# A change to a kernel

A Trainium2 kernel in raw Bass for eight cores. Each change is traced through the code before it is run; then its result is given, and at the end why.

## The inputs

From the reference program:

~~~python
kernel_name = 'mk_seq_preln_d1_jaxref_2048_64ff3f'
~~~

The reference program's inputs, by name, type and shape, before any split over the cores:

~~~text
L0_attn_x: float32 [2, 4096, 2048]
L0_attn_Wqkv: float32 [2048, 6144]
L0_attn_bqkv: float32 [6144]
L0_attn_Wout: float32 [2048, 2048]
L0_attn_bout: float32 [2048]
L0_attn_slopes: float32 [16]
L0_ffn_w_gate: float32 [2048, 8]
L0_ffn_wi_0: float32 [8, 2048, 1024]
L0_ffn_wi_1: float32 [8, 2048, 1024]
L0_ffn_wo: float32 [8, 1024, 2048]
~~~

## The kernel

This version passes the check below. Parts that the changes do not touch are left out, as marked.

~~~python
import contextlib
import numpy as np
import ml_dtypes
import concourse.bass as bass
import concourse.mybir as mybir
from concourse.bass_utils import run_bass_kernel_spmd
F32 = mybir.dt.float32
BF16 = mybir.dt.bfloat16
U32 = mybir.dt.uint32
AF = mybir.ActivationFunctionType
ALU = mybir.AluOpType
P = 128
NT = 8
NPT = 24
NTT = NPT + NT
H = 16
NPAIR = 8
C = 2048
NCH = 16
NE = 8
M = 1024
NHC = 8
KB = 1024
KiB = 1024
NB = 23
NW = 5
NW2 = 4
NCONV = (NE - 1) * NW * 2
BIG = 20000
NMT = 4
NYB = 3
NCR = 8 + 8 + 64 + 64 + NB + NB + 1 + 1 + 1 + NW
def build_program():
    nc = bass.Bass("TRN2", target_bir_lowering=False)
    stack = contextlib.ExitStack()
    def dram(name, shape, dtype, kind):
        return nc.dram_tensor(name, shape, dtype, kind=kind).ap()
    d_x = dram("xs", [KB, C], F32, "ExternalInput")
    d_xp = dram("xp", [NPT * P, C], F32, "ExternalInput")
    d_wkv = dram("wkv_im", [NPAIR, P, NCH * 512], F32, "ExternalInput")
    d_wq = dram("wq_im", [NPAIR, P, NCH * 256], F32, "ExternalInput")
    d_bkv = dram("bkv_im", [NPAIR, 512], F32, "ExternalInput")
    d_bq = dram("bq_im", [P, H], F32, "ExternalInput")
# ... lines 44 to 48 left out
    d_sq = dram("c_sq", [P, 4 * P], BF16, "ExternalInput")
    d_pts = dram("c_pts", [P, 2 * (NPT + 1)], F32, "ExternalInput")
# ... lines 51 to 57 left out
    d_meta = dram("metad", [NE * KB + NB * P, NMT], F32, "Internal")
    d_wb = dram("wbd", [(NE - 1) * NW * P, 4 * C], BF16, "Internal")
    d_aT = dram("aTd", [NPAIR, P, 2 * KB], BF16, "Internal")
    B = 18 * KiB
    def at(name, shape, dtype, off):
        return nc.alloc_sbuf_tensor_at(name, shape, dtype, offset=B + off)
    s_xT = at("s_xT", [P, NTT * C], BF16, 0)
    s_wkv = at("s_wkv", [P, 2 * NCH * 512], BF16, 128 * KiB)
# ... lines 66 to 71 left out
    s_wgf = at("s_wgf", [P, NCH * NE], F32, 160 * KiB)
    o = 176 * KiB
    def nxt(name, shape, dtype):
        nonlocal o
        h = at(name, shape, dtype, o)
        o += (int(np.prod(shape[1:])) * (2 if dtype == BF16 else 4) + 31) // 32 * 32
        return h
    s_qT = nxt("s_qT", [P, 2 * KB], BF16)
    s_qdT = nxt("s_qdT", [P, 2 * KB], BF16)
    s_sq = nxt("s_sq", [P, 4 * P], BF16)
# ... lines 82 to 86 left out
    s_bq = nxt("s_bq", [P, H], F32)
    s_slo = nxt("s_slo", [P, H], F32)
    s_negs = nxt("s_negs", [P, H], F32)
    s_dcoef = nxt("s_dcoef", [P, H], F32)
    s_pts = nxt("s_pts", [P, 2 * (NPT + 1)], F32)
    s_rs = nxt("s_rs", [P, (NPT + 1) * H], F32)
    NKV = 6
    o_kv = o
    s_kv = nxt("s_kv", [P, NKV * 512], BF16)
    NKP = 4
# ... lines 97 to 101 left out
    s_wg = nxt("s_wg", [P, NCH * NE], BF16)
# ... lines 103 to 120 left out
    def nxr(name, shape, dtype):
        nonlocal r
        h = at(name, shape, dtype, r)
        r += (int(np.prod(shape[1:])) * (2 if dtype == BF16 else 4) + 31) // 32 * 32
        return h
    s_lgt = nxr("s_lgt", [P, NE], F32)
    s_max8 = nxr("s_max8", [P, NE], F32)
    s_idx8 = nxr("s_idx8", [P, NE], U32)
    s_idxf = nxr("s_idxf", [P, 2], F32)
    s_dx = nxr("s_dx", [P, 1], F32)
    s_den = nxr("s_den", [P, 1], F32)
    s_oh = nxr("s_oh", [P, 2 * NE], F32)
    s_ohs = nxr("s_ohs", [P, NE], BF16)
    s_rk = nxr("s_rk", [P, NE], F32)
    s_ohr = nxr("s_ohr", [P, 2 * NE], F32)
    s_pos = nxr("s_pos", [P, 2 * 2], U32)
    s_posf = nxr("s_posf", [P, 2], F32)
    s_meta = nxr("s_meta", [P, 2 * 2 * NMT], F32)
    s_sec = nxr("s_sec", [P, 1], F32)
    s_tok = nxr("s_tok", [P, 2], F32)
    s_carry = nxr("s_carry", [P, NE], F32)
    s_cnt = nxr("s_cnt", [P, NE], F32)
    assert r <= o_bkv + 2 * KiB, r - o_bkv
    s_wo = at("s_wo", [P, 4 * 2 * C], BF16, 0)
    s_xg = at("s_xg", [P, 3 * C], BF16, 32 * KiB)
    s_xgT = at("s_xgT", [P, 2 * C], BF16, 44 * KiB)
    s_silu = at("s_silu", [P, 2 * KB], BF16, 52 * KiB)
# ... lines 148 to 172 left out
    def rtcols(n):
        nonlocal q
        q += n
        return s_rt[:, q - n:q]
    c_iota8, c_e1024, c_thr, c_pre = rtcols(8), rtcols(8), rtcols(64), rtcols(64)
    c_b, c_bp, c_p, c_pw, c_pw2, c_w128 = rtcols(NB), rtcols(NB), rtcols(1), rtcols(1), rtcols(1), rtcols(NW)
    def xr(tt):
        return (s_xr0, s_xr1, s_xr2)[tt % 3]
    def xn(tt):
        return s_xn1 if tt % 2 else s_xn0
    def staged(c):
        return s_st1 if c else s_st0
    def piece(c):
        if c < 4:
            return s_wi[:, c * 4 * C:(c + 1) * 4 * C]
        if c < NW:
            return s_wo[:, 0:4 * C]
        return s_wo[:, (c - 1) * C:c * C]
    def wcount(b, c):
        return 16 * (b + 2) if c < NW else 16 * (b + 1)
    c_ident = s_sq[:, 0:P]
    c_diff = s_sq[:, P:2 * P]
    c_tri = s_sq[:, 2 * P:3 * P]
    c_iota = s_sq[:, 3 * P:4 * P]
    pbs = [stack.enter_context(nc.psum_tensor(f"pb{i}", [P, 512], F32)) for i in range(8)]
    def pbank(i, n=512):
        return pbs[i].ap()[:, 0:n]
    def pbankb(i, n):
        return pbs[i].ap().bitcast(BF16)[:, 0:n]
    def sem(name):
        return stack.enter_context(nc.semaphore(name))
    def semn(name, n=2):
        return [sem(name + str(i)) for i in range(n)]
    d_const, d_wkvl, d_wql, d_bkvl = sem("d_const"), semn("d_wkvl"), sem("d_wql"), sem("d_bkvl")
    d_xl, d_aTo, d_aTl, d_wo2l = semn("d_xl", 3), sem("d_aTo"), sem("d_aTl"), semn("d_wo2l", 16)
    d_boutl, d_xrl, d_x1o, d_xno = sem("d_boutl"), semn("d_xrl", 3), semn("d_x1o", 3), semn("d_xno")
    d_init, d_initp, d_rtl, d_cv, d_ms = sem("d_init"), sem("d_initp"), sem("d_rtl"), semn("d_cv"), semn("d_ms")
    d_mt, d_xg, d_w, d_sc = semn("d_mt", 4), semn("d_xg", 3), semn("d_w", NW + NW2), [semn("d_s" + k, NYB) for k in "ab"]
    a_neg, a_con, a_dec, a_qrow, a_std, a_ln, a_te = (sem(n) for n in ("a_neg", "a_con", "a_dec", "a_qrow", "a_std", "a_ln", "a_te"))
    a_kp, a_kt, a_o, a_q = sem("a_kp"), sem("a_kt"), sem("a_o"), sem("a_q")
    a_dx, a_xt, a_sl, a_y = sem("a_dx"), sem("a_xt"), sem("a_sl"), sem("a_y")
    v_own, v_set, v_rs, v_dec = sem("v_own"), sem("v_set"), sem("v_rs"), sem("v_dec")
    v_agg, v_nmr, v_te, v_kv, v_s, v_sbf = (sem(n) for n in ("v_agg", "v_nmr", "v_te", "v_kv", "v_s", "v_sbf"))
    v_scm, v_qd, v_res, v_mx, v_oh, v_pos = (sem(n) for n in ("v_scm", "v_qd", "v_res", "v_mx", "v_oh", "v_pos"))
    v_pr, v_cp = sem("v_pr"), semn("v_cp")
    v_midx, v_widx, v_xt, v_in, v_it, v_y = (sem(n) for n in ("v_midx", "v_widx", "v_xt", "v_in", "v_it", "v_y"))
    p_tp, p_kv, p_su, p_q, p_kt, p_sc, p_o = (sem(n) for n in ("p_tp", "p_kv", "p_su", "p_q", "p_kt", "p_sc", "p_o"))
    p_op, p_g, p_rk = sem("p_op"), sem("p_g"), sem("p_rk")
    p_xt, p_f1, p_it, p_f2 = sem("p_xt"), sem("p_f1"), sem("p_it"), sem("p_f2")
    g_xb = sem("g_xb")
    def xbuf(n):
        return n % 3 if n <= 26 else (n - 27) % 2
    def xprev(n):
        before = [m for m in range(n) if xbuf(m) == xbuf(n)]
        return before[-1] if before else None
    def xuse(n):
        return len([m for m in range(n + 1) if xbuf(m) == xbuf(n)])
    def xtile(n):
        b = xbuf(n)
        return s_xi2[:, :] if b == 2 else s_xi01[:, b * C:(b + 1) * C]
    def xhat(n):
        return s_xh1 if n % 2 else s_xh0
    def tbank(n):
        if n >= 28:
            return 7, 2
        return (4, 5) if n % 2 else (6, 7)
    def units(p):
        if p == 0:
            seq = []
            for t in range(NTT):
                seq.append(("kv", t))
                if t == 25:
                    seq += [("q", 0), ("q", 1)]
                if t == 29:
                    seq += [("q", 2), ("q", 3)]
            return seq
        return [("q", g) for g in range(4)] + [("kv", t) for t in range(NTT)]
    def slots_after(p, unit):
        kind, i = unit
        if kind == "kv":
            return [(p, i - NPT)] if i >= NPT else []
        return [(p - 1, 8 + i)] if p >= 1 else []
    QBANK = (7, 2, 7, 2)
    def kvstep(p, t):
        return NTT * p + t
    def su(p, t):
        return 31 * p + t
    def kvsl(s, a, b):
        base = (s % NKV) * 512
        return s_kv[:, base + a:base + b]
    def kpsl(m, hh):
        base = (m % NKP) * 256 + hh * P
        return s_kp[:, base:base + P]
    def in_slot(j, lag):
        c = j - lag
        return c if 0 <= c < NT else None
    OPBANK = ((0, 1), (3, 7))
    def sync_program(sp):
        def load_x(n):
            if xprev(n) is not None:
                sp.wait_ge(a_ln, xprev(n) + 1)
            src = d_xp[n * P:(n + 1) * P, :] if n < NPT else d_x[(n - NPT) * P:(n - NPT + 1) * P, :]
            sp.dma_start(out=xtile(n), in_=src).then_inc(d_xl[xbuf(n)], 16)
        load_x(0)
        for dst, src in ((s_sq[:], d_sq), (s_pts[:], d_pts), (s_bq[:], d_bq),
                         (s_slo[:], d_slopes.partition_broadcast(P)), (s_wgf[:], d_wg)):
            sp.dma_start(out=dst, in_=src).then_inc(d_const, 16)
        sp.dma_start(out=s_bkv[:], in_=d_bkv[0:1, :].partition_broadcast(P)).then_inc(d_bkvl, 16)
        for n in range(1, NTT):
            load_x(n)
        sp.dma_start(out=d_y[KB:KB + P, :], in_=d_zero).then_inc(d_init, 16)
        sp.dma_start(out=d_meta, in_=d_minit).then_inc(d_init, 16)
        for p in range(1, NPAIR):
            sp.wait_ge(v_kv, NTT * p)
            sp.dma_start(out=s_bkv[:], in_=d_bkv[p:p + 1, :].partition_broadcast(P)).then_inc(d_bkvl, 16)
            sp.wait_ge(a_o, NT * p)
            sp.dma_start(out=d_aT[p - 1], in_=s_aT[:]).then_inc(d_aTo, 16)
        sp.wait_ge(p_q, 4 * NPAIR)
        sp.dma_start(out=s_bout[:], in_=d_bout.partition_broadcast(P)).then_inc(d_boutl, 16)
        for p in range(NPAIR - 1):
            sp.wait_ge(d_aTo, 16 * (NPAIR - 1))
            sp.wait_ge(p_kv, kvstep(NPAIR - 1, 16 + p) + 1)
            sp.dma_start(out=s_aTr[:, p * 2 * KB:(p + 1) * 2 * KB], in_=d_aT[p]).then_inc(d_aTl, 16)
        def load_xr(tt):
            sp.dma_start(out=xr(tt)[:, :], in_=d_x[tt * P:(tt + 1) * P, :]).then_inc(d_xrl[tt % 3], 16)
        sp.wait_ge(p_kv, NTT * NPAIR)
        load_xr(0)
        load_xr(2)
        sp.wait_ge(v_kv, NTT * NPAIR)
        sp.dma_start(out=s_rt[:], in_=d_rt).then_inc(d_rtl, 16)
        sp.wait_ge(v_scm, NT * NPAIR)
        sp.dma_start(out=s_tri2[:], in_=d_tri).then_inc(d_rtl, 16)
        sp.wait_ge(p_o, NT * NPAIR)
        load_xr(1)
        for tt in range(NT):
            if 1 <= tt <= NT - 3:
                sp.wait_ge(d_x1o[(tt - 1) % 3], 16 * ((tt - 1) // 3 + 1))
                load_xr(tt + 2)
            rows = slice(tt * P, (tt + 1) * P)
            sp.wait_ge(v_res, 2 * (tt + 1))
            sp.dma_start(out=d_y[rows, :], in_=xr(tt)[:, :]).then_inc(d_x1o[tt % 3], 16)
            sp.wait_ge(a_ln, NTT + tt + 1)
            sp.dma_start(out=d_xn[rows, :], in_=xn(tt)[:, :]).then_inc(d_xno[tt % 2], 16)
    def pool_program(po):
        def load_wkv(p):
            if p == 1:
                po.wait_ge(a_ln, NTT)
            elif p >= 2:
                po.wait_ge(p_kv, NTT * (p - 1))
            for hf in range(2):
                dst = s_wkv[:, (p % 2) * 8192 + hf * 4096:(p % 2) * 8192 + (hf + 1) * 4096]
                po.dma_start(out=dst, in_=d_wkv[p, :, hf * 4096:(hf + 1) * 4096]).then_inc(d_wkvl[hf], 16)
        def load_wq(p):
            if p == 0:
                po.wait_ge(v_set, 2)
            else:
                po.wait_ge(p_q, 4 * p)
            po.dma_start(out=s_wq[:], in_=d_wq[p]).then_inc(d_wql, 16)
        def convert(i):
            if i >= 2:
                po.wait_ge(d_cv[i % 2], 16 * (i // 2))
            g, cs = i // 2, slice(i % 2 * 2 * C, (i % 2 + 1) * 2 * C)
            po.dma_start(out=d_wb[g * P:(g + 1) * P, cs], in_=d_wffn[(NW + g) * P:(NW + g + 1) * P, cs]).then_inc(d_cv[i % 2], 16)
        load_wkv(0)
        load_wq(0)
        po.dma_start(out=d_xn[KB:KB + P, :], in_=d_zero).then_inc(d_initp, 16)
        for i in range(6):
            po.wait_ge(a_ln, 8 + 4 * i)
            convert(i)
        load_wkv(1)
        for p in range(1, NPAIR):
            load_wq(p)
            if p >= 2:
                for i in range(11 * p - 16, min(11 * p - 5, NCONV)):
                    convert(i)
            if p + 1 < NPAIR:
                load_wkv(p + 1)
        for h in range(H):
            po.wait_ge(p_kv, kvstep(NPAIR - 1, h) + 1)
            po.dma_start(out=s_wo2[:, h * C:(h + 1) * C], in_=d_wout[h * P:(h + 1) * P, :]).then_inc(d_wo2l[h], 16)
        po.wait_ge(p_kv, NTT * NPAIR)
        def load_first(c):
            if c < NW:
                for hf in range(2):
                    cs = slice(hf * 2 * C, (hf + 1) * 2 * C)
                    po.dma_start(out=piece(c)[:, cs], in_=d_wffn[c * P:(c + 1) * P, cs]).then_inc(d_w[c], 16)
            else:
                po.dma_start(out=piece(c), in_=d_wo32[(c - NW) * P:(c - NW + 1) * P, :]).then_inc(d_w[c], 16)
        def scatter_meta(tt):
            par = tt % 2
            po.wait_ge(v_pos, tt + 1)
            for k in range(2):
                po.indirect_dma_start(
                    d_meta, bass.IndirectOffsetOnAxis(ap=s_pos[:, 2 * par + k:2 * par + k + 1], axis=0),
                    s_meta[:, NMT * (2 * par + k):NMT * (2 * par + k + 1)], None).then_inc(d_ms[par], 16)
        def add_bout(tt):
            po.wait_ge(d_xrl[tt % 3], 16 * (tt // 3 + 1))
            po.tensor_tensor(xr(tt)[:, :], xr(tt)[:, :], s_bout[:], ALU.add).then_inc(g_xb, 1)
        for c in range(3):
            load_first(c)
        po.wait_ge(d_boutl, 16)
        po.wait_ge(d_init, 32)
        po.wait_ge(d_initp, 16)
        for tt in range(NT):
# ... lines 377 to 381 left out
        po.wait_ge(d_x1o[0], 48)
        po.wait_ge(a_ln, NTT + 7)
        load_first(3)
        scatter_meta(NT - 2)
        scatter_meta(NT - 1)
        def gather_meta(b):
            po.indirect_dma_start(s_mt[:, NMT * b:NMT * (b + 1)], None, d_meta,
                                  bass.IndirectOffsetOnAxis(ap=s_midx[:, b:b + 1], axis=0)).then_inc(d_mt[b % 4], 16)
        def tokens(b, col=0):
            return bass.IndirectOffsetOnAxis(ap=s_mt[:].bitcast(U32)[:, NMT * b + col:NMT * b + col + 1], axis=0)
        def gather_x(b):
            po.wait_ge(d_mt[b % 4], 16 * (b // 4 + 1))
            if b >= 3:
                po.wait_ge(p_xt, 2 * (b - 2))
            po.indirect_dma_start(s_xg[:, (b % 3) * C:(b % 3 + 1) * C], None, d_xn, tokens(b),
                                  bounds_check=last_tok if b >= 3 else last_x, oob_is_err=False).then_inc(d_xg[b % 3], 16)
        def gather_w2(b, i):
            po.indirect_dma_start(piece(NW + i), None, d_wo32,
                                  bass.IndirectOffsetOnAxis(ap=s_widx2[:, b * NW2 + i:b * NW2 + i + 1], axis=0),
                                  bounds_check=last_row2, oob_is_err=False).then_inc(d_w[NW + i], 16)
        def gather_staged(b, c):
            if b == 1:
                po.wait_ge(v_pr, c + 1)
            else:
                po.wait_ge(v_cp[c], b - 1)
            gather_w(b, c)
        def gather_w(b, c):
            dst = staged(c)[:] if c < 2 else piece(c)
            po.indirect_dma_start(dst, None, d_wb,
                                  bass.IndirectOffsetOnAxis(ap=s_widx[:, b * NW + c:b * NW + c + 1], axis=0),
                                  bounds_check=last_row, oob_is_err=False).then_inc(d_w[c], 16)
        def scatter_y(b, second):
            if second:
                if b >= 1:
                    po.wait_ge(d_sc[0][(b - 1) % NYB], 16 * ((b - 1) // NYB + 1))
            else:
                po.wait_ge(a_y, 2 * (b + 1))
                po.wait_ge(v_y, 2 * (b + 1))
            po.indirect_dma_start(d_y, tokens(b, 2 + second), s_yb[:, (b % NYB) * C:(b % NYB + 1) * C], None,
                                  compute_op=ALU.add, bounds_check=last_tok, oob_is_err=False).then_inc(d_sc[second][b % NYB], 16)
        last_tok, last_x = po.to_reg(KB - 1), po.to_reg(KB + P - 1)
        po.wait_ge(v_midx, 1)
        po.wait_ge(d_ms[0], 16 * NT)
        po.wait_ge(d_ms[1], 16 * NT)
        for b in range(4):
            gather_meta(b)
        po.wait_ge(d_xno[0], 64)
        po.wait_ge(d_xno[1], 64)
        gather_x(0)
        gather_x(1)
        po.wait_ge(p_op, 2 * NT)
        for c in range(4, NW + NW2):
            load_first(c)
        last_row = po.to_reg((NE - 1) * NW * P - 1)
        last_row2 = po.to_reg(NE * NW2 * P - 1)
        po.wait_ge(v_widx, 2)
        for par in range(2):
            po.wait_ge(d_cv[par], 16 * NCONV // 2)
        po.wait_ge(d_x1o[0], 48)
        po.wait_ge(d_x1o[1], 48)
        po.wait_ge(d_x1o[2], 32)
        for b in range(NB):
            if b == 0:
                gather_staged(1, 0)
                gather_staged(1, 1)
            if b + 2 < NB:
                gather_x(b + 2)
            if b + 4 < NB:
                gather_meta(b + 4)
            if b + 2 < NB:
                gather_staged(b + 2, 0)
                gather_staged(b + 2, 1)
            if b + 1 < NB:
                for c in range(2, 4):
                    po.wait_ge(p_f1, 8 * b + 2 * c + 2)
                    gather_w(b + 1, c)
            if b >= 1:
                po.wait_ge(p_f2, 8 * (b - 1) + 4)
                gather_w(b, 4)
                for i in range(NW2):
                    po.wait_ge(p_f2, 8 * (b - 1) + 5 + i)
                    gather_w2(b, i)
                scatter_y(b - 1, 0)
                scatter_y(b - 1, 1)
        scatter_y(NB - 1, 0)
        scatter_y(NB - 1, 1)
        for b in range(NB - NYB, NB):
            po.wait_ge(d_sc[0][b % NYB], 16 * (b // NYB + 1))
            po.wait_ge(d_sc[1][b % NYB], 16 * (b // NYB + 1))
    def scalar_program(act):
        act.wait_ge(v_set, 3)
        for t in range(NPT + 1):
            act.activation(s_rs[:, t * H:(t + 1) * H], s_negs[:], AF.Exp, scale=s_pts[:, t:t + 1]).then_inc(a_con, 1)
        act.activation(s_dcoef[:], s_negs[:], AF.Exp, scale=float(P)).then_inc(a_con, 1)
        def exp_qrow(p):
            for hh in range(2):
                act.activation(s_qrow[:, hh * P:(hh + 1) * P], c_iota, AF.Exp,
                               scale=s_negs[:, 2 * p + hh:2 * p + hh + 1]).then_inc(a_qrow, 1)
        def exp_decay(p):
            if p >= 1:
                act.wait_ge(v_scm, NT * p)
            for hh in range(2):
                act.activation(s_dec[:, hh * P:(hh + 1) * P], c_diff, AF.Exp,
                               scale=s_negs[:, 2 * p + hh:2 * p + hh + 1]).then_inc(a_dec, 1)
        exp_qrow(0)
        exp_decay(0)
        def std(n, par):
            act.wait_ge(v_agg, n + 1)
            act.activation(s_rstd[:, par:par + 1], s_aggr[:, 2 * par + 1:2 * par + 2], AF.Sqrt, bias=s_eps[:]).then_inc(a_std, 1)
        def apply(n, src, dst, par):
            act.wait_ge(v_nmr, n + 1)
            if n >= 2:
                act.wait_ge(p_tp, 2 * (n - 1))
            act.activation(dst, src, AF.Identity, bias=s_nmr[:, par:par + 1], scale=s_rstd[:, par:par + 1]).then_inc(a_ln, 1)
        def evict_t(n):
            act.wait_ge(p_tp, 2 * n + 1)
            act.copy(s_xT[:, n * C:n * C + KB], pbankb(tbank(n)[0], KB)).then_inc(a_te, 1)
        def first_norm(n):
            apply(n, xtile(n), xhat(n)[:, :], n % 2)
        def kprime(p, t):
            s, m = kvstep(p, t), su(p, t)
            act.wait_ge(v_kv, s + 1)
            if p == 0 and t == 0:
                act.wait_ge(v_rs, 1)
            if m >= NKP:
                act.wait_ge(p_su, m - NKP + 1)
            col = min(t, NPT) * H + 2 * p
            act.activation(kpsl(m, 0), kvsl(s, 0, P), AF.Identity, scale=s_rs[:, col:col + 1])
            act.activation(kpsl(m, 1), kvsl(s, P, 2 * P), AF.Identity, scale=s_rs[:, col + 1:col + 2]).then_inc(a_kp, 1)
        def slot(p, j):
            c = in_slot(j, 2)
# ... lines 513 to 519 left out
            if c is not None:
                k = NT * p + c
                act.wait_ge(p_o, k + 1)
                if p == 0 and c == 0:
                    act.wait_ge(p_tp, 2 * NTT)
                if p >= 1 and c == 0:
                    act.wait_ge(d_aTo, 16 * p)
                dst = s_aT[:].rearrange("p (h t) -> p h t", h=2)[:, :, c * P:(c + 1) * P]
                act.copy(dst, pbank(6, 256).rearrange("p (h t) -> p h t", h=2)).then_inc(a_o, 1)
        def evict_q(p, g):
            q = 4 * p + g
            half, hh = g // 2, g % 2
            act.wait_ge(p_q, q + 1)
            if p >= 1:
                act.wait_ge(p_sc, NT * (p - 1) + 4 * (half + 1))
            dst = s_qT[:, hh * KB + half * 512:hh * KB + (half + 1) * 512]
            act.activation(dst, pbank(QBANK[g]), AF.Identity, bias=s_bq[:, 2 * p + hh:2 * p + hh + 1]).then_inc(a_q, 1)
        std(0, 0)
        first_norm(0)
        std(1, 1)
        first_norm(1)
        evict_t(0)
        std(2, 0)
        first_norm(2)
        evict_t(1)
        std(3, 1)
        for p in range(NPAIR):
            for unit in units(p):
                kind, i = unit
                if kind == "kv":
                    if p == 0:
                        if i + 2 < NTT:
                            evict_t(i + 2)
                        if i + 3 < NTT:
                            first_norm(i + 3)
# ... lines 555 to 571 left out
        def evict_t2(tt):
            n = NTT + tt
            act.wait_ge(p_tp, 2 * n + 1)
            act.copy(s_x2T[:, (tt % 2) * C:(tt % 2) * C + KB], pbankb(4, KB)).then_inc(a_te, 1)
        def gate_exp(tt):
            act.wait_ge(v_mx, tt + 1)
            act.activation(s_dx[:], s_max8[:, 0:1], AF.Exp, bias=s_max8[:, 1:2], scale=-1.0).then_inc(a_dx, 1)
        for tt in range(NT):
            n, par = NTT + tt, tt % 2
# ... lines 581 to 583 left out
            if tt >= 2:
                act.wait_ge(d_xno[par], 16 * (tt // 2))
            apply(n, xr(tt)[:, :], xn(tt)[:, :], par)
            if tt >= 1:
# ... lines 588 to 590 left out
        def evict_x(b):
            act.wait_ge(p_xt, 2 * b + 1)
            act.copy(s_xgT[:, (b % 2) * C:(b % 2) * C + KB], pbankb(6, KB)).then_inc(a_xt, 1)
        def silu(b):
            par = b % 2
            act.wait_ge(p_f1, 8 * (b + 1))
            if b >= 2:
                act.wait_ge(v_in, 2 * (b - 1))
            for i in range(2):
                act.activation(s_silu[:, par * KB + i * 512:par * KB + (i + 1) * 512], pbank(i), AF.Silu).then_inc(a_sl, 1)
        def evict_y(b, half):
            act.wait_ge(p_f2, 8 * b + 4 * half + 4)
            if half == 0 and b >= NYB:
                act.wait_ge(d_sc[0][b % NYB], 16 * (b // NYB))
                act.wait_ge(d_sc[1][b % NYB], 16 * (b // NYB))
            y0 = (b % NYB) * C + half * KB
            act.activation(s_yb[:, y0:y0 + 512], pbank(4), AF.Copy, scale=s_mt[:, NMT * b + 1:NMT * b + 2]).then_inc(a_y, 1)
        evict_x(0)
        for b in range(NB):
# ... lines 610 to 616 left out
        evict_y(NB - 1, 0)
        evict_y(NB - 1, 1)
    def vector_program(ve):
        own = 0
        def then_own(inst):
            nonlocal own
            own += 1
            inst.then_inc(v_own, 1)
        ve.memset(s_eps[:], 1e-5).then_inc(v_set, 1)
        ve.wait_ge(d_const, 5 * 16)
        ve.tensor_copy(s_wg[:], s_wgf[:]).then_inc(v_set, 1)
        ve.tensor_scalar(s_negs[:], s_slo[:], -1.0, None, ALU.mult).then_inc(v_set, 1)
        def stats(n, xsl, par):
            stt = s_stat[:, par * 24:par * 24 + 24]
            for q in range(4):
                then_own(ve.bn_stats(stt[:, 6 * q:6 * q + 6], xsl[:, 512 * q:512 * (q + 1)]))
            ve.wait_ge(v_own, own)
            if n >= 2:
                ve.wait_ge(a_ln, n - 1)
            ve.bn_aggr(s_aggr[:, par * 2:par * 2 + 2], stt).then_inc(v_agg, 1)
        def scales(n, par):
            rst = s_rstd[:, par:par + 1]
            ve.wait_ge(a_std, n + 1)
            then_own(ve.reciprocal(rst, rst))
            ve.wait_ge(v_own, own)
            ve.tensor_scalar(s_nmr[:, par:par + 1], s_aggr[:, 2 * par:2 * par + 1], rst, -1.0, ALU.mult, ALU.mult).then_inc(v_nmr, 1)
        def first_stats(n):
            ve.wait_ge(d_xl[xbuf(n)], 16 * xuse(n))
            stats(n, xtile(n), n % 2)
        def evict_t(n):
            ve.wait_ge(p_tp, 2 * n + 2)
            ve.tensor_copy(s_xT[:, n * C + KB:(n + 1) * C], pbankb(tbank(n)[1], KB)).then_inc(v_te, 1)
        def evict_kv(p, t):
            s = kvstep(p, t)
            ve.wait_ge(p_kv, s + 1)
            if t == 0:
                ve.wait_ge(d_bkvl, 16 * (p + 1))
            u = s - NKV
            if u >= 0:
# ... lines 656 to 661 left out
        def mask_decay(p):
            ve.wait_ge(a_dec, 2 * (p + 1))
            ve.tensor_tensor(s_dec[:].rearrange("p (h t) -> p h t", h=2), s_dec[:].rearrange("p (h t) -> p h t", h=2),
                             c_tri.unsqueeze(1).broadcast_to([P, 2, P]), ALU.mult).then_inc(v_dec, 1)
        def first_state(p):
            k = NT * p
            ve.wait_ge(p_su, su(p, NPT))
            if p >= 1:
                ve.wait_ge(v_sbf, k)
                ve.wait_ge(p_o, k - 3)
            ve.tensor_copy(s_S[:], pbank(2, 256)).then_inc(v_s, 1)
            ve.tensor_copy(s_Sbf[:, (k % 4) * 256:(k % 4 + 1) * 256], pbank(2, 256)).then_inc(v_sbf, 1)
        def slot(p, j):
# ... lines 675 to 691 left out
            if c is not None:
# ... lines 693 to 696 left out
                if k >= 2:
                    ve.wait_ge(p_o, k - 1)
                ve.tensor_tensor(s_scm[:, (k % 2) * 256:(k % 2 + 1) * 256], pbank(5, 256), s_dec[:], ALU.mult).then_inc(v_scm, 1)
        def evict_q(p, g):
            q = 4 * p + g
            half, hh = g // 2, g % 2
            ve.wait_ge(a_q, q + 1)
            if g == 0:
                ve.wait_ge(a_qrow, 2 * (p + 1))
            if p >= 1:
                ve.wait_ge(p_o, NT * (p - 1) + 4 * (half + 1))
            dst = s_qdT[:, hh * KB + half * 512:hh * KB + (half + 1) * 512]
            row = s_qrow[:, hh * P:(hh + 1) * P].unsqueeze(1).broadcast_to([P, 4, P])
            ve.scalar_tensor_tensor(dst.rearrange("p (c t) -> p c t", c=4), pbank(QBANK[g]).rearrange("p (c t) -> p c t", c=4),
                                    s_bq[:, 2 * p + hh:2 * p + hh + 1], row, ALU.add, ALU.mult).then_inc(v_qd, 1)
        first_stats(0)
        scales(0, 0)
        first_stats(1)
        scales(1, 1)
        first_stats(2)
        scales(2, 0)
        evict_t(0)
        first_stats(3)
        scales(3, 1)
        evict_t(1)
        ve.wait_ge(a_con, NPT + 2)
        rs3 = s_rs[:].rearrange("p (t h) -> p t h", h=H)
        mask = s_pts[:, NPT + 1:].unsqueeze(2).broadcast_to([P, NPT + 1, H])
        ve.tensor_tensor(rs3, rs3, mask, ALU.mult).then_inc(v_rs, 1)
        mask_decay(0)
        for p in range(NPAIR):
            for unit in units(p):
                kind, i = unit
                if kind == "kv":
                    if p == 0:
                        if i + 2 < NTT:
                            evict_t(i + 2)
                        if i + 4 < NTT:
                            first_stats(i + 4)
# ... lines 736 to 753 left out
        def residual(tt, half):
            ve.wait_ge(p_op, 2 * tt + half + 1)
            if half == 0:
                ve.wait_ge(g_xb, tt + 1)
            for b in range(2):
                cs = slice(half * KB + b * 512, half * KB + (b + 1) * 512)
                res = ve.tensor_tensor(xr(tt)[:, cs], pbank(OPBANK[half][b]), xr(tt)[:, cs], ALU.add)
            res.then_inc(v_res, 1)
        def evict_t2(tt):
            n = NTT + tt
            ve.wait_ge(p_tp, 2 * n + 2)
            ve.tensor_copy(s_x2T[:, (tt % 2) * C + KB:(tt % 2 + 1) * C], pbankb(5, KB)).then_inc(v_te, 1)
        def chain(inst):
            then_own(inst)
            ve.wait_ge(v_own, own)
        oh3 = s_oh[:].rearrange("p (k e) -> p k e", k=2)
        ohr3 = s_ohr[:].rearrange("p (k e) -> p k e", k=2)
        def top2(tt):
            par = tt % 2
            ve.wait_ge(p_g, tt + 1)
            chain(ve.tensor_copy(s_lgt[:], pbank(6, NE)))
            if tt >= 1:
                ve.wait_ge(a_dx, tt)
            ve.max(s_max8[:], s_lgt[:]).then_inc(v_mx, 1)
            ve.wait_ge(v_mx, tt + 1)
            chain(ve.max_index(s_idx8[:], s_max8[:], s_lgt[:]))
            chain(ve.tensor_copy(s_idxf[:], s_idx8[:, 0:2]))
            if tt == 0:
                ve.wait_ge(d_rtl, 32)
                then_own(ve.tensor_copy(s_carry[:], c_e1024))
            then_own(ve.tensor_scalar(s_sec[:], s_idxf[:, 0:1], s_idxf[:, 1:2], float(BIG), ALU.is_gt, ALU.mult))
            for k in range(2):
                then_own(ve.tensor_scalar(oh3[:, k, :], c_iota8, s_idxf[:, k:k + 1], None, ALU.is_equal))
            ve.wait_ge(v_own, own)
            ve.tensor_tensor(s_ohs[:], oh3[:, 0, :], oh3[:, 1, :], ALU.add).then_inc(v_oh, 1)
            ve.wait_ge(a_dx, tt + 1)
            chain(ve.tensor_scalar(s_den[:], s_dx[:], 1.0, None, ALU.add))
            if tt >= 2:
                ve.wait_ge(d_ms[par], 32 * (tt // 2))
            m0 = 2 * NMT * par
            w1, w2 = s_meta[:, m0 + 1:m0 + 2], s_meta[:, m0 + NMT + 1:m0 + NMT + 2]
            chain(ve.reciprocal(w1, s_den[:]))
            then_own(ve.tensor_mul(w2, s_dx[:], w1))
            mu = s_meta[:].bitcast(U32)
            chain(ve.tensor_scalar(s_tok[:, 0:1], c_p, s_sec[:], float(tt * P), ALU.add, ALU.add))
            then_own(ve.tensor_scalar(s_tok[:, 1:2], c_p, s_sec[:], float(BIG + tt * P), ALU.subtract, ALU.add))
            for k in range(2):
                then_own(ve.tensor_scalar(mu[:, m0 + NMT * k:m0 + NMT * k + 1], c_p, float(tt * P), None, ALU.add))
            ve.wait_ge(v_own, own)
            then_own(ve.tensor_copy(mu[:, m0 + 2:m0 + 4], s_tok[:]))
            for k in range(2):
                then_own(ve.tensor_copy(mu[:, m0 + NMT + 2 + k:m0 + NMT + 3 + k], s_tok[:, 1 - k:2 - k]))
            ve.wait_ge(p_rk, tt + 1)
            chain(ve.tensor_tensor(s_rk[:], pbank(2)[:, 0:NE], s_carry[:], ALU.add))
            then_own(ve.tensor_tensor(s_carry[:], pbank(2)[:, NE:2 * NE], s_carry[:], ALU.add))
            chain(ve.tensor_tensor(ohr3, oh3, s_rk[:].unsqueeze(1).broadcast_to([P, 2, NE]), ALU.mult))
            chain(ve.tensor_reduce(s_posf[:], ohr3, mybir.AxisListType.X, ALU.add))
            ve.tensor_copy(s_pos[:, 2 * par:2 * par + 2], s_posf[:]).then_inc(v_pos, 1)
        for tt in range(NT):
            n, par = NTT + tt, tt % 2
            residual(tt, 0)
            if tt >= 2:
                top2(tt - 2)
            residual(tt, 1)
            ve.wait_ge(v_res, 2 * (tt + 1))
            stats(n, xr(tt), par)
            scales(n, par)
            if tt >= 1:
                evict_t2(tt - 1)
# ... lines 823 to 829 left out
        AX = mybir.AxisListType.X
# ... lines 831 to 843 left out
        chain(ve.scalar_tensor_tensor(s_row[:], s_eb[:, 1:NB + 1], float(KB), c_bp, ALU.mult, ALU.add))
        ve.scalar_tensor_tensor(s_midx[:], s_off[:], -float(P), s_row[:], ALU.mult, ALU.add).then_inc(v_midx, 1)
        then_own(ve.tensor_tensor(s_chg[:], s_eb[:, 1:NB + 1], s_eb[:, 0:NB], ALU.is_gt))
        chain(ve.tensor_scalar(s_wr[:], s_eb[:, 1:NB + 1], float(NW * P), c_pw, ALU.mult, ALU.add))
# ... lines 848 to 854 left out
        def evict_x(b):
            ve.wait_ge(p_xt, 2 * b + 2)
            ve.tensor_copy(s_xgT[:, (b % 2) * C + KB:(b % 2 + 1) * C], pbankb(7, KB)).then_inc(v_xt, 1)
        def product(b):
            par = b % 2
            for i in range(2):
                sl = slice(par * KB + i * 512, par * KB + (i + 1) * 512)
                ve.wait_ge(a_sl, 2 * b + i + 1)
                ve.tensor_tensor(s_inter[:, sl], s_silu[:, sl], pbank(2 + i), ALU.mult).then_inc(v_in, 1)
        def evict_i(b):
            ve.wait_ge(p_it, b + 1)
            ve.tensor_copy(s_inT[:, (b % 2) * KB:(b % 2 + 1) * KB], pbankb(0, KB)).then_inc(v_it, 1)
        def evict_y(b, half):
            ve.wait_ge(p_f2, 8 * b + 4 * half + 4)
            if half == 0:
                ve.wait_ge(d_mt[b % 4], 16 * (b // 4 + 1))
                if b >= NYB:
                    ve.wait_ge(d_sc[0][b % NYB], 16 * (b // NYB))
                    ve.wait_ge(d_sc[1][b % NYB], 16 * (b // NYB))
            y0 = (b % NYB) * C + half * KB + 512
            ve.tensor_scalar(s_yb[:, y0:y0 + 512], pbank(5), s_mt[:, NMT * b + 1:NMT * b + 2], None, ALU.mult).then_inc(v_y, 1)
        def prime(c):
            ve.wait_ge(d_w[c], wcount(0, c))
            if c == 1:
                ve.wait_ge(d_ms[0], 16 * NT)
                ve.wait_ge(d_ms[1], 16 * NT)
                ve.wait_ge(v_widx, 2)
            for i in range(4):
                cp = ve.tensor_copy(staged(c)[:, i * C:(i + 1) * C], piece(c)[:, i * C:(i + 1) * C])
            cp.then_inc(v_pr, 1)
        def copy_staged(b, c):
            ve.wait_ge(d_w[c], wcount(b, c))
            ve.wait_ge(p_f1, 8 * (b - 1) + 2 * c + 2)
            if b == 1:
                ve.wait_ge(v_pr, c + 1)
            for i in range(4):
                cp = ve.tensor_copy(piece(c)[:, i * C:(i + 1) * C], staged(c)[:, i * C:(i + 1) * C])
            cp.then_inc(v_cp[c], 1)
# ... lines 893 to 901 left out
                evict_y(b - 1, 0)
            if b + 1 < NB:
                evict_x(b + 1)
            evict_i(b)
            if b >= 1:
                evict_y(b - 1, 1)
        evict_y(NB - 1, 0)
        evict_y(NB - 1, 1)
    def tensor_program(te):
        te.wait_ge(d_const, 5 * 16)
        def transposes(n, banks, src):
            te.wait_ge(a_ln, n + 1)
            for i in range(2):
                for q in range(8):
                    ch = 8 * i + q
                    tp = te.transpose(pbankb(banks[i], KB)[:, q * P:(q + 1) * P], src[:, ch * P:(ch + 1) * P], c_ident)
                tp.then_inc(p_tp, 1)
        def first_transposes(n):
            if n >= 28:
                te.wait_ge(v_qd, 2)
            prev = n - 1 if n >= 29 else n - 2
            if prev >= 0:
                te.wait_ge(a_te, prev + 1)
                te.wait_ge(v_te, prev + 1)
            transposes(n, tbank(n), xhat(n))
        def project_kv(p, t):
            s = kvstep(p, t)
            if s >= 2:
                te.wait_ge(v_kv, s - 1)
            if p == 0:
                te.wait_ge(a_te, t + 1)
                te.wait_ge(v_te, t + 1)
            for ch in range(NCH):
                if t == 0 and ch % 8 == 0:
                    te.wait_ge(d_wkvl[ch // 8], 16 * (p + 1))
                w0 = (p % 2) * 8192 + ch * 512
                mm = te.matmul(pbank(s % 2), s_xT[:, t * C + ch * P:t * C + (ch + 1) * P], s_wkv[:, w0:w0 + 512],
                               start=(ch == 0), stop=(ch == NCH - 1))
            mm.then_inc(p_kv, 1)
        def state(p, t):
            s, m = kvstep(p, t), su(p, t)
            te.wait_ge(a_kp, m + 1)
            if t == 0 and p >= 1:
                te.wait_ge(v_sbf, NT * (p - 1) + 1)
                te.wait_ge(v_qd, 4 * p + 4)
            for hh in range(2):
                mm = te.matmul(pbank(2)[:, hh * P:(hh + 1) * P], kpsl(m, hh), kvsl(s, 256 + hh * P, 256 + (hh + 1) * P),
                               start=(t == 0 and hh == 0), stop=(t == NPT - 1), skip_group_check=True)
            mm.then_inc(p_su, 1)
        def slot(p, j):
# ... lines 952 to 999 left out
        def project_q(p, g):
            half, hh = g // 2, g % 2
            q = 4 * p + g
            if g == 0:
                te.wait_ge(d_wql, 16 * (p + 1))
            if p == 0:
                if g == 0:
# ... lines 1007 to 1038 left out
        def transposes2(tt):
            n = NTT + tt
            te.wait_ge(a_te, n)
            te.wait_ge(v_te, n)
            transposes(n, (4, 5), xn(tt))
        def gate(tt):
            n = NTT + tt
            te.wait_ge(a_te, n + 1)
            te.wait_ge(v_te, n + 1)
            if tt >= 1:
                te.wait_ge(v_oh, tt)
            for ch in range(NCH):
                mm = te.matmul(pbank(6, NE), s_x2T[:, (tt % 2) * C + ch * P:(tt % 2) * C + (ch + 1) * P],
                               s_wg[:, ch * NE:(ch + 1) * NE], start=(ch == 0), stop=(ch == NCH - 1))
            mm.then_inc(p_g, 1)
        def rank(tt):
            if tt == 0:
                te.wait_ge(d_rtl, 32)
            te.wait_ge(v_oh, tt + 1)
            if tt >= 1:
                te.wait_ge(v_pos, tt)
            te.matmul(pbank(2)[:, 0:NE], s_tri2[:, 0:P], s_ohs[:], start=True, stop=True, skip_group_check=True)
            te.matmul(pbank(2)[:, NE:2 * NE], s_tri2[:, P:2 * P], s_ohs[:], start=False, stop=True,
                      skip_group_check=True).then_inc(p_rk, 1)
        first_transposes(0)
        first_transposes(1)
        for p in range(NPAIR):
            for unit in units(p):
                kind, i = unit
                if kind == "kv":
                    if p == 0 and i + 2 < NTT:
                        first_transposes(i + 2)
                    project_kv(p, i)
                    if 1 <= i <= NPT:
                        state(p, i - 1)
                else:
                    project_q(p, i)
                for sl in slots_after(p, unit):
                    slot(*sl)
        last = NPAIR - 1
        te.wait_ge(v_kv, NTT * NPAIR)
        project_out(0, 0, range(14))
        slot(last, 8)
# ... lines 1082 to 1087 left out
        for tt in range(NT):
# ... lines 1089 to 1105 left out
        def transposes_x(b):
            te.wait_ge(d_xg[b % 3], 16 * (b // 3 + 1))
            if b >= 1:
                te.wait_ge(a_xt, b)
                te.wait_ge(v_xt, b)
            for i in range(2):
                for q in range(8):
                    ch = 8 * i + q
                    tp = te.transpose(pbankb(6 + i, KB)[:, q * P:(q + 1) * P],
                                      s_xg[:, (b % 3) * C + ch * P:(b % 3) * C + (ch + 1) * P], c_ident)
                tp.then_inc(p_xt, 1)
        def transposes_i(b):
            te.wait_ge(v_in, 2 * (b + 1))
            for hc in range(NHC):
                tp = te.transpose(pbankb(0, KB)[:, hc * P:(hc + 1) * P],
                                  s_inter[:, (b % 2) * KB + hc * P:(b % 2) * KB + (hc + 1) * P], c_ident)
            tp.then_inc(p_it, 1)
        def ffn1(b):
# ... lines 1124 to 1128 left out
            for ch in range(NCH):
                if ch % 4 == 0:
                    if ch < 8 and b >= 1:
                        te.wait_ge(v_cp[ch // 4], b)
                    else:
                        te.wait_ge(d_w[ch // 4], wcount(b, ch // 4))
                lhs = s_xgT[:, (b % 2) * C + ch * P:(b % 2) * C + (ch + 1) * P]
                for i in range(4):
# ... lines 1137 to 1174 left out
_PROG_CACHE = {}
def _get_program():
    if "prog" not in _PROG_CACHE:
        _PROG_CACHE["prog"] = build_program()
    return _PROG_CACHE["prog"]
# ... lines 1180 to 1245 left out
def kernel(L0_attn_x, L0_attn_Wqkv, L0_attn_bqkv, L0_attn_Wout, L0_attn_bout,
           L0_attn_slopes, L0_ffn_w_gate, L0_ffn_wi_0, L0_ffn_wi_1, L0_ffn_wo):
    nc = _get_program()
    in_maps = make_in_maps(L0_attn_x, L0_attn_Wqkv, L0_attn_bqkv, L0_attn_Wout, L0_attn_bout,
                           L0_attn_slopes, L0_ffn_w_gate, L0_ffn_wi_0, L0_ffn_wi_1, L0_ffn_wo)
    res = run_bass_kernel_spmd(nc, in_maps, core_ids=list(range(8)))
    shards = [res.results[r]["y"][:KB] for r in range(8)]
    out = np.stack(shards, axis=0).reshape(2, 4 * KB, C).astype(np.float32)
    return out
~~~

## The check

Each version is built for the chip and then run in the instruction-level simulator with its race detector on. The run must end, and the outputs must be finite and agree with the reference within bounds. A version can fail by a data race, a semaphore race, a deadlock, NaN or inf, wrong values, a read of memory that it has not written, or a refusal by the build. The simulator fills memory that was never written with NaN and refuses most reads of bytes that still belong to an earlier tile.

## Change 1, to the kernel above

~~~diff
--- before.py
+++ after.py
@@ -133,9 +133,9 @@
     s_ohs = nxr("s_ohs", [P, NE], BF16)
     s_rk = nxr("s_rk", [P, NE], F32)
     s_ohr = nxr("s_ohr", [P, 2 * NE], F32)
-    s_pos = nxr("s_pos", [P, 2 * 2], U32)
+    s_pos = nxr("s_pos", [P, NT * 2], U32)
     s_posf = nxr("s_posf", [P, 2], F32)
-    s_meta = nxr("s_meta", [P, 2 * 2 * NMT], F32)
+    s_meta = nxr("s_meta", [P, NT * 2 * NMT], F32)
     s_sec = nxr("s_sec", [P, 1], F32)
     s_tok = nxr("s_tok", [P, 2], F32)
     s_carry = nxr("s_carry", [P, NE], F32)
@@ -203,7 +203,7 @@
         return stack.enter_context(nc.semaphore(name))
     def semn(name, n=2):
         return [sem(name + str(i)) for i in range(n)]
-    d_const, d_wkvl, d_wql, d_bkvl = sem("d_const"), semn("d_wkvl"), sem("d_wql"), sem("d_bkvl")
+    d_id, d_const, d_wkvl, d_wql, d_bkvl = sem("d_id"), sem("d_const"), semn("d_wkvl", 4), sem("d_wql"), sem("d_bkvl")
     d_xl, d_aTo, d_aTl, d_wo2l = semn("d_xl", 3), sem("d_aTo"), sem("d_aTl"), semn("d_wo2l", 16)
     d_boutl, d_xrl, d_x1o, d_xno = sem("d_boutl"), semn("d_xrl", 3), semn("d_x1o", 3), semn("d_xno")
     d_init, d_initp, d_rtl, d_cv, d_ms = sem("d_init"), sem("d_initp"), sem("d_rtl"), semn("d_cv"), semn("d_ms")
@@ -274,7 +274,8 @@
             src = d_xp[n * P:(n + 1) * P, :] if n < NPT else d_x[(n - NPT) * P:(n - NPT + 1) * P, :]
             sp.dma_start(out=xtile(n), in_=src).then_inc(d_xl[xbuf(n)], 16)
         load_x(0)
-        for dst, src in ((s_sq[:], d_sq), (s_pts[:], d_pts), (s_bq[:], d_bq),
+        sp.dma_start(out=s_sq[:], in_=d_sq).then_inc(d_id, 16)
+        for dst, src in ((s_pts[:], d_pts), (s_bq[:], d_bq),
                          (s_slo[:], d_slopes.partition_broadcast(P)), (s_wgf[:], d_wg)):
             sp.dma_start(out=dst, in_=src).then_inc(d_const, 16)
         sp.dma_start(out=s_bkv[:], in_=d_bkv[0:1, :].partition_broadcast(P)).then_inc(d_bkvl, 16)
@@ -314,17 +315,18 @@
             sp.wait_ge(a_ln, NTT + tt + 1)
             sp.dma_start(out=d_xn[rows, :], in_=xn(tt)[:, :]).then_inc(d_xno[tt % 2], 16)
     def pool_program(po):
-        def load_wkv(p):
+        def load_wkv(p, quarters=range(4)):
             if p == 1:
                 po.wait_ge(a_ln, NTT)
             elif p >= 2:
                 po.wait_ge(p_kv, NTT * (p - 1))
-            for hf in range(2):
-                dst = s_wkv[:, (p % 2) * 8192 + hf * 4096:(p % 2) * 8192 + (hf + 1) * 4096]
-                po.dma_start(out=dst, in_=d_wkv[p, :, hf * 4096:(hf + 1) * 4096]).then_inc(d_wkvl[hf], 16)
+            for q in quarters:
+                dst = s_wkv[:, (p % 2) * 8192 + q * 2048:(p % 2) * 8192 + (q + 1) * 2048]
+                po.dma_start(out=dst, in_=d_wkv[p, :, q * 2048:(q + 1) * 2048]).then_inc(d_wkvl[q], 16)
         def load_wq(p):
             if p == 0:
                 po.wait_ge(v_set, 2)
+                po.wait_ge(a_ln, 8)
             else:
                 po.wait_ge(p_q, 4 * p)
             po.dma_start(out=s_wq[:], in_=d_wq[p]).then_inc(d_wql, 16)
@@ -335,16 +337,21 @@
             po.dma_start(out=d_wb[g * P:(g + 1) * P, cs], in_=d_wffn[(NW + g) * P:(NW + g + 1) * P, cs]).then_inc(d_cv[i % 2], 16)
         load_wkv(0)
         load_wq(0)
+        done = 0
+        for i in range(4):
+            po.wait_ge(a_ln, 14 + 4 * i)
+            convert(done)
+            done += 1
+        load_wkv(1, range(2))
+        load_wq(1)
+        load_wkv(1, range(2, 4))
         po.dma_start(out=d_xn[KB:KB + P, :], in_=d_zero).then_inc(d_initp, 16)
-        for i in range(6):
-            po.wait_ge(a_ln, 8 + 4 * i)
-            convert(i)
-        load_wkv(1)
         for p in range(1, NPAIR):
-            load_wq(p)
             if p >= 2:
-                for i in range(11 * p - 16, min(11 * p - 5, NCONV)):
-                    convert(i)
+                load_wq(p)
+                for i in range(11):
+                    convert(done)
+                    done += 1
             if p + 1 < NPAIR:
                 load_wkv(p + 1)
         for h in range(H):
@@ -363,8 +370,8 @@
             po.wait_ge(v_pos, tt + 1)
             for k in range(2):
                 po.indirect_dma_start(
-                    d_meta, bass.IndirectOffsetOnAxis(ap=s_pos[:, 2 * par + k:2 * par + k + 1], axis=0),
-                    s_meta[:, NMT * (2 * par + k):NMT * (2 * par + k + 1)], None).then_inc(d_ms[par], 16)
+                    d_meta, bass.IndirectOffsetOnAxis(ap=s_pos[:, 2 * tt + k:2 * tt + k + 1], axis=0),
+                    s_meta[:, NMT * (2 * tt + k):NMT * (2 * tt + k + 1)], None).then_inc(d_ms[par], 16)
         def add_bout(tt):
             po.wait_ge(d_xrl[tt % 3], 16 * (tt // 3 + 1))
             po.tensor_tensor(xr(tt)[:, :], xr(tt)[:, :], s_bout[:], ALU.add).then_inc(g_xb, 1)
@@ -423,12 +430,14 @@
         po.wait_ge(v_midx, 1)
         po.wait_ge(d_ms[0], 16 * NT)
         po.wait_ge(d_ms[1], 16 * NT)
-        for b in range(4):
-            gather_meta(b)
+        gather_meta(0)
+        gather_meta(1)
         po.wait_ge(d_xno[0], 64)
         po.wait_ge(d_xno[1], 64)
         gather_x(0)
         gather_x(1)
+        gather_meta(2)
+        gather_meta(3)
         po.wait_ge(p_op, 2 * NT)
         for c in range(4, NW + NW2):
             load_first(c)
@@ -448,9 +457,6 @@
                 gather_x(b + 2)
             if b + 4 < NB:
                 gather_meta(b + 4)
-            if b + 2 < NB:
-                gather_staged(b + 2, 0)
-                gather_staged(b + 2, 1)
             if b + 1 < NB:
                 for c in range(2, 4):
                     po.wait_ge(p_f1, 8 * b + 2 * c + 2)
@@ -463,16 +469,15 @@
                     gather_w2(b, i)
                 scatter_y(b - 1, 0)
                 scatter_y(b - 1, 1)
+            if b + 2 < NB:
+                gather_staged(b + 2, 0)
+                gather_staged(b + 2, 1)
         scatter_y(NB - 1, 0)
         scatter_y(NB - 1, 1)
         for b in range(NB - NYB, NB):
             po.wait_ge(d_sc[0][b % NYB], 16 * (b // NYB + 1))
             po.wait_ge(d_sc[1][b % NYB], 16 * (b // NYB + 1))
     def scalar_program(act):
-        act.wait_ge(v_set, 3)
-        for t in range(NPT + 1):
-            act.activation(s_rs[:, t * H:(t + 1) * H], s_negs[:], AF.Exp, scale=s_pts[:, t:t + 1]).then_inc(a_con, 1)
-        act.activation(s_dcoef[:], s_negs[:], AF.Exp, scale=float(P)).then_inc(a_con, 1)
         def exp_qrow(p):
             for hh in range(2):
                 act.activation(s_qrow[:, hh * P:(hh + 1) * P], c_iota, AF.Exp,
@@ -483,8 +488,6 @@
             for hh in range(2):
                 act.activation(s_dec[:, hh * P:(hh + 1) * P], c_diff, AF.Exp,
                                scale=s_negs[:, 2 * p + hh:2 * p + hh + 1]).then_inc(a_dec, 1)
-        exp_qrow(0)
-        exp_decay(0)
         def std(n, par):
             act.wait_ge(v_agg, n + 1)
             act.activation(s_rstd[:, par:par + 1], s_aggr[:, 2 * par + 1:2 * par + 2], AF.Sqrt, bias=s_eps[:]).then_inc(a_std, 1)
@@ -534,11 +537,18 @@
                 act.wait_ge(p_sc, NT * (p - 1) + 4 * (half + 1))
             dst = s_qT[:, hh * KB + half * 512:hh * KB + (half + 1) * 512]
             act.activation(dst, pbank(QBANK[g]), AF.Identity, bias=s_bq[:, 2 * p + hh:2 * p + hh + 1]).then_inc(a_q, 1)
+        act.wait_ge(v_set, 1)
         std(0, 0)
         first_norm(0)
+        evict_t(0)
+        act.wait_ge(v_set, 3)
+        for t in range(NPT + 1):
+            act.activation(s_rs[:, t * H:(t + 1) * H], s_negs[:], AF.Exp, scale=s_pts[:, t:t + 1]).then_inc(a_con, 1)
+        act.activation(s_dcoef[:], s_negs[:], AF.Exp, scale=float(P)).then_inc(a_con, 1)
+        exp_qrow(0)
+        exp_decay(0)
         std(1, 1)
         first_norm(1)
-        evict_t(0)
         std(2, 0)
         first_norm(2)
         evict_t(1)
@@ -623,9 +633,6 @@
             own += 1
             inst.then_inc(v_own, 1)
         ve.memset(s_eps[:], 1e-5).then_inc(v_set, 1)
-        ve.wait_ge(d_const, 5 * 16)
-        ve.tensor_copy(s_wg[:], s_wgf[:]).then_inc(v_set, 1)
-        ve.tensor_scalar(s_negs[:], s_slo[:], -1.0, None, ALU.mult).then_inc(v_set, 1)
         def stats(n, xsl, par):
             stt = s_stat[:, par * 24:par * 24 + 24]
             for q in range(4):
@@ -711,14 +718,18 @@
                                     s_bq[:, 2 * p + hh:2 * p + hh + 1], row, ALU.add, ALU.mult).then_inc(v_qd, 1)
         first_stats(0)
         scales(0, 0)
+        evict_t(0)
+        ve.wait_ge(d_id, 16)
+        ve.wait_ge(d_const, 4 * 16)
+        ve.tensor_copy(s_wg[:], s_wgf[:]).then_inc(v_set, 1)
+        ve.tensor_scalar(s_negs[:], s_slo[:], -1.0, None, ALU.mult).then_inc(v_set, 1)
         first_stats(1)
         scales(1, 1)
         first_stats(2)
         scales(2, 0)
-        evict_t(0)
         first_stats(3)
+        evict_t(1)
         scales(3, 1)
-        evict_t(1)
         ve.wait_ge(a_con, NPT + 2)
         rs3 = s_rs[:].rearrange("p (t h) -> p t h", h=H)
         mask = s_pts[:, NPT + 1:].unsqueeze(2).broadcast_to([P, NPT + 1, H])
@@ -769,7 +780,6 @@
         oh3 = s_oh[:].rearrange("p (k e) -> p k e", k=2)
         ohr3 = s_ohr[:].rearrange("p (k e) -> p k e", k=2)
         def top2(tt):
-            par = tt % 2
             ve.wait_ge(p_g, tt + 1)
             chain(ve.tensor_copy(s_lgt[:], pbank(6, NE)))
             if tt >= 1:
@@ -788,9 +798,7 @@
             ve.tensor_tensor(s_ohs[:], oh3[:, 0, :], oh3[:, 1, :], ALU.add).then_inc(v_oh, 1)
             ve.wait_ge(a_dx, tt + 1)
             chain(ve.tensor_scalar(s_den[:], s_dx[:], 1.0, None, ALU.add))
-            if tt >= 2:
-                ve.wait_ge(d_ms[par], 32 * (tt // 2))
-            m0 = 2 * NMT * par
+            m0 = 2 * NMT * tt
             w1, w2 = s_meta[:, m0 + 1:m0 + 2], s_meta[:, m0 + NMT + 1:m0 + NMT + 2]
             chain(ve.reciprocal(w1, s_den[:]))
             then_own(ve.tensor_mul(w2, s_dx[:], w1))
@@ -808,7 +816,7 @@
             then_own(ve.tensor_tensor(s_carry[:], pbank(2)[:, NE:2 * NE], s_carry[:], ALU.add))
             chain(ve.tensor_tensor(ohr3, oh3, s_rk[:].unsqueeze(1).broadcast_to([P, 2, NE]), ALU.mult))
             chain(ve.tensor_reduce(s_posf[:], ohr3, mybir.AxisListType.X, ALU.add))
-            ve.tensor_copy(s_pos[:, 2 * par:2 * par + 2], s_posf[:]).then_inc(v_pos, 1)
+            ve.tensor_copy(s_pos[:, 2 * tt:2 * tt + 2], s_posf[:]).then_inc(v_pos, 1)
         for tt in range(NT):
             n, par = NTT + tt, tt % 2
             residual(tt, 0)
@@ -908,7 +916,7 @@
         evict_y(NB - 1, 0)
         evict_y(NB - 1, 1)
     def tensor_program(te):
-        te.wait_ge(d_const, 5 * 16)
+        te.wait_ge(d_id, 16)
         def transposes(n, banks, src):
             te.wait_ge(a_ln, n + 1)
             for i in range(2):
@@ -932,8 +940,8 @@
                 te.wait_ge(a_te, t + 1)
                 te.wait_ge(v_te, t + 1)
             for ch in range(NCH):
-                if t == 0 and ch % 8 == 0:
-                    te.wait_ge(d_wkvl[ch // 8], 16 * (p + 1))
+                if t == 0 and ch % 4 == 0:
+                    te.wait_ge(d_wkvl[ch // 4], 16 * (p + 1))
                 w0 = (p % 2) * 8192 + ch * 512
                 mm = te.matmul(pbank(s % 2), s_xT[:, t * C + ch * P:t * C + (ch + 1) * P], s_wkv[:, w0:w0 + 512],
                                start=(ch == 0), stop=(ch == NCH - 1))
@@ -1061,14 +1069,16 @@
             te.matmul(pbank(2)[:, NE:2 * NE], s_tri2[:, P:2 * P], s_ohs[:], start=False, stop=True,
                       skip_group_check=True).then_inc(p_rk, 1)
         first_transposes(0)
-        first_transposes(1)
         for p in range(NPAIR):
             for unit in units(p):
                 kind, i = unit
                 if kind == "kv":
-                    if p == 0 and i + 2 < NTT:
+                    if p == 0 and 1 <= i < NTT - 2:
                         first_transposes(i + 2)
                     project_kv(p, i)
+                    if p == 0 and i == 0:
+                        first_transposes(1)
+                        first_transposes(2)
                     if 1 <= i <= NPT:
                         state(p, i - 1)
                 else:
~~~

### Trace

1. Hunks in order.
- `s_pos` becomes `[P, NT * 2]`, `s_meta` becomes `[P, NT * 2 * NMT]`.
- New semaphore `d_id`; `d_wkvl` goes from 2 to 4.
- sync: `s_sq` counts on `d_id`, four loads remain on `d_const`.
- Pool: `load_wkv` in quarters; `load_wq(0)` also waits `a_ln` 8; converts renumbered by `done`; the p=1 weights and the `d_xn` zero row are reordered.
- `scatter_meta` indexes by `tt`.
- `gather_meta(2)`, `(3)` follow `gather_x(1)`; `gather_staged(b + 2, ...)` follows `scatter_y(b - 1, ...)`.
- scalar: constants move after `evict_t(0)`.
- vector: constants move after `evict_t(0)`; `evict_t(1)` precedes `scales(3, 1)`; `top2` indexes by `tt` and loses a `d_ms` wait.
- tensor: waits `d_id`; four `d_wkvl` waits; transposes 1 and 2 move after `project_kv(0, 0)`.

2. Space. `s_pos` goes from 16 bytes (padded to 32) to 64, `s_meta` from 64 to 256: growth 224 bytes. The printed `nxr` tensors now sum to 864 bytes: 192 through `s_den`, 384 through `s_ohr`, 448 through `s_pos`, 480 through `s_posf`, 736 through `s_meta`, then four of 32. The limit is `r <= o_bkv + 2 * KiB`. The start of `r` is in lines left out; a start at `o_bkv` leaves 1184 bytes. Placements of `s_st0` and `s_st1` are also unseen. `prime(1)` still waits for all of `d_ms`.

3. Semaphore number. Three are added to about 119, against the 256 on the core, of which some are reserved.

4. Do constants still arrive before their readers? `d_const` receives `s_pts`, `s_bq`, `s_slo`, `s_wgf`: 64, matching `ve.wait_ge(d_const, 4 * 16)`. Vector waits `d_id` 16 as well before raising `v_set` to 2 and 3. Scalar waits `v_set` 3 before reading `s_pts`, `s_negs`, `c_iota`, `c_diff`; `s_bq` reads come later still. `c_tri` in `mask_decay` follows vector's own `d_id` wait. The tensor engine reads `c_ident` after `d_id`. `s_eps` is written at `v_set` 1, and scalar waits for that before `std(0, 0)`. Every moved read has its writer ahead.

5. Can start-up deadlock? Vector runs stats 0, scalar raises `a_std` 1, vector `v_nmr` 1, scalar `a_ln` 1, tensor transposes 0 give `p_tp` 2. Both `evict_t(0)` run: `a_te` 1, `v_te` 1. Vector raises `v_set` 3; scalar does 25 exps plus one (`a_con` 26 = NPT + 2), then `a_qrow` 2, `a_dec` 2, `std(1, 1)`. Tensor meanwhile runs `project_kv(0, 0)`, needing `a_te` 1, `v_te` 1 and four quarters that Pool issues unconditionally. Then transposes 1 need `a_ln` 2, transposes 2 need `a_ln` 3 and `a_te`, `v_te` 1. `first_norm(2)` needs `p_tp` 2, already there. Vector's `first_stats(3)` needs `a_ln` 2; its `evict_t(1)` needs `p_tp` 4, from transposes 1. Scalar's `evict_t(1)` needs `p_tp` 3, then `std(3, 1)` feeds `scales(3, 1)`. No edge points backwards.

6. Trips of the transposes. `1 <= i < NTT - 2` gives i = 1..29, n = 3..31; with 0, 1, 2 all 32 appear once, in order. At i=1, n=3 waits `a_te` 2 and `v_te` 2, freeing banks 4 and 5. A middle trip, i=14, n=16, waits 15 for banks 6 and 7. The last, n=31, waits 31 (banks 7, 2) and `v_qd` 2; q units 0 and 1 follow t=25, before n=28 at i=26. Bank 0 of `project_kv(0, 0)` is apart from 4 to 7.

7. Does the delayed `load_wq(0)` starve anybody? It waits `v_set` 2, which still protects `s_wgf` at 160 KiB, and `a_ln` 8, produced by `first_norm(7)` at i=4. The first q unit follows t=25. Converts wait `a_ln` 14, 18, 22, 26; `first_norm(26)` comes at i=23. None of these needs a later Pool instruction.

8. Pair 1 weights. `load_wkv(1, range(2))` waits `a_ln` 32, `load_wq(1)` waits `p_q` 4, reached after t=29 with pair 0's `s_wq`. Quarters 2 and 3 follow. Pair 1 begins with q units, so `d_wql` 32 then `d_wkvl[q]` 32 are all supplied. Loop p=1 skips `load_wq` and issues `load_wkv(2)` after `p_kv` 32; p=2..7 load wq 2..7. A quarter is 2048 columns, four chunks of 512, so `ch // 4` matches the written bytes.

9. Convert count: 4 + 6 × 11 = 70 = NCONV, last index 69. Each `d_cv` reaches 560, as the later wait asks. Index 4 waits `d_cv[0]` 32, given by 0 and 2.

10. Can `d_wkvl[2]` >= 32 be met by pair 2's increments while pair 1's quarter is in flight? Pool issues pair 2 after `p_kv` 32, which does not state that pair 1 landed. Quarters 2 and 3 now issue after `p_q` 4, closer to `p_kv` 32 than before. The Trainium skill warns that two in-flight DMAs sharing a semaphore can satisfy such a wait early. The old code had the same unordered pair of loads with halves, both on the Pool queue, so perhaps the graph relation is not new; only the gap shrank. Two projections (t=30 and 31) and their slots separate the events. This remains a risk, not a certain failure.

11. Metadata. `top2` writes `m0 = 8 * tt`, up to 56..63 of 64, and `s_pos` up to column 15 of 16. `scatter_meta` reads columns 4(2tt+k) and 2tt+k, the same ones, after `v_pos` tt+1. All four fields are written. The removed `d_ms` wait guarded slot reuse, and no slot is reused now. No printed use of `par` remains in `top2`. Totals: 4 × 2 × 16 = 128 = 16·NT on each `d_ms`.

12. Gather order. `gather_x(0)` and `(1)` use `d_mt[0]` and `d_mt[1]`, still issued before. Blocks 2 and 3 are issued before the loop's `gather_x(2)`, which waits `d_mt[2]`.

13. Moved `gather_staged`. At b=0 it now follows gathers waiting `p_f1` 6 and 8, then waits `v_cp` 1. At b=10 it follows `scatter_y(9, ...)`, needing `a_y` and `v_y` 20, then waits `v_cp` 11. At b=20 it fetches block 22, the last. Could vector block on this gather before producing `v_y` 20? The consumer `copy_staged(12, c)` also waits `p_f1` 90 or 92, so it belongs with block 11's `ffn1`; `evict_y(9, 1)` is in vector's trip 10. The call place of `copy_staged` and the `ffn1`/`ffn2` order are left out. Everything block 11's `ffn1` needs from chunks 2 and 3 is issued before the moved gather, and chunk 4 at trip 11 never depended on it being earlier. Staged bytes are protected by `v_cp`.

14. Weighing. Start-up, counts, indices and the reordered gathers close. The riskiest new access is the staged refill, closed by `po.wait_ge(v_cp[c], b - 1)`; the remaining doubt is the shared `d_wkvl` count for adjacent pairs, then unseen overlays. The version is expected to pass.

Verdict before the run: it passes the check (chance of passing: 83 in 100).

### Result

The version failed with a semaphore race.

~~~text
SemaphoreRace: PE (I-8067) waits for semaphore $104 d_wkvl2 >= 32, which can be met by Pool (I-324) (incremented it to 32) and also by Pool (I-330) (incremented it to 48): on hardware the wait may pass after either.
~~~

## Trying a fix

Step 10 found it: PE's pair 1 wait `d_wkvl2 >= 32` counts I-324, pair 1's quarter 2, but pair 2's I-330 adds 48 ordered after neither. Pool must wait for each quarter's previous load before issuing the next; placing that in `load_wkv` covers all four semaphores and every pair.

~~~diff
--- before.py
+++ after.py
@@ -322,4 +322,6 @@
                 po.wait_ge(p_kv, NTT * (p - 1))
             for q in quarters:
+                if p >= 1:
+                    po.wait_ge(d_wkvl[q], 16 * p)
                 dst = s_wkv[:, (p % 2) * 8192 + q * 2048:(p % 2) * 8192 + (q + 1) * 2048]
                 po.dma_start(out=dst, in_=d_wkv[p, :, q * 2048:(q + 1) * 2048]).then_inc(d_wkvl[q], 16)
~~~

Before pair p's quarter q is issued, `d_wkvl[q]` must hold 16 * p, exactly the earlier pairs' total, so I-330 follows I-324's increment. The awaited loads were all issued earlier by Pool and need nothing later, so no cycle arises. No semaphore or byte is added. The remaining risk is a second fault behind this one, in the moved staged gathers, the metadata growth or an unseen overlay. Chance of passing: 80 in 100.

The patched version passed the check.

The pass confirms that `po.wait_ge(d_wkvl[q], 16 * p)` cures the fault; the patched version was not run on a chip. "I-330 adds 48" is wrong: it adds 16 and reaches 48. "Pool must wait" for the previous load is too strong, since an issue ordered after PE's wait would serve too. Pool gives up issuing past an unfinished quarter. At p=1 the wait adds no needed order, because `a_ln` 32 already follows PE's pair 0 waits.

## Why change 1 failed

An increment that a wait for at least a count did not count is safe when it is ordered after the wait or after the increments that the wait counted; this is settled from the tools' source. `load_wkv(2)` had only `p_kv` 32, which precedes PE's pair 1 wait and shows nothing of pair 1's load. Sharing the Pool queue does not order the writes.

Before the change pair 1's loads were all issued at `a_ln` 32, ahead of `load_wq(1)`. Afterwards quarters 2 and 3 followed `p_q` 4, with t=30, its slot and t=31 left before `p_kv` 32. `load_wq(1)` and quarter 2 are 3 MiB, at least about 7.2 µs at the 435 GB/s fabric ceiling, against about 6.9 µs for 32 warm matmuls plus one slot. These are estimates; the overlap was not timed.

A chip could be harmed: the Trainium skill's DMA page says early engine completions of a second DMA on one semaphore can fill the first one's count, so PE could read bytes not yet landed.

The trace in hindsight. Step 10 reached the right semaphore and the right two loads, then let them go: "the graph relation is not new; only the gap shrank". It took "Two projections (t=30 and 31) and their slots" for a separation without counting bytes, and set aside the warning it had just cited. It also counted one slot too many: t=31's slot comes after `project_kv(0, 31)`, whose end is `p_kv` 32, so only t=30's slot lies in the gap.

The unordered pair of loads was indeed old. The passing kernel has no wait that shows pair 1's load landed before pair 2's is issued, but there all of pair 1's loads were issued ahead of `load_wq(1)`, and PE waits `d_wql` 32 before its `d_wkvl` waits. Quarters 0 and 1 kept the early place at `a_ln` 32, which `first_norm(31)` produces at i=28; the message names `d_wkvl2`, one of the two that moved. The patched version waits for every quarter and pair, so it no longer depends on that gap.

Step 14 ranked the staged refill above this doubt. Step 7 also slips: `a_ln` 26 comes from `first_norm(25)` at i=22, not `first_norm(26)` at i=23; nothing turns on it.

To carry over. When a change issues a load later, check every following load that counts on the same semaphore: it is safe if some wait shows the earlier load's full count, or the reader's wait for it, before the next is issued. Where only elapsed time separated them, the order was never there: add the wait.
